# A change to a kernel

A Trainium2 kernel in raw Bass. Each change is traced through the code before it is run; then its result is given, and at the end why.

## The inputs

From the reference program:

~~~python
kernel_name = 'mk_adj_preln_d4_adj_r2_6e7de7'
~~~

The reference program's inputs, by name, type and shape:

~~~text
x: float32 [1354, 256]
adj: float32 [1354, 1354]
L0_gnn_t: float32 [1]
L0_gnn_weight: float32 [256, 256]
L1_gnn_W1: float32 [256, 64]
L1_gnn_W2: float32 [64, 64]
L1_gnn_W3: float32 [256, 64]
L1_gnn_U1: float32 [2, 256, 256]
L1_gnn_U2: float32 [2, 256, 256]
L1_gnn_U3: float32 [2, 256, 256]
L1_gnn_gamma: float32 [256]
L1_gnn_beta: float32 [256]
L2_gnn_Wq: float32 [256, 2048]
L2_gnn_Wk: float32 [256, 2048]
L2_gnn_Wv: float32 [256, 2048]
L2_gnn_Wout: float32 [2048, 256]
L3_gnn_W_sa: float32 [256, 256]
L3_gnn_a_sa: float32 [1, 512]
L3_gnn_W_gcnb: float32 [256, 256]
L3_gnn_b_gcnb: float32 [256]
L3_gnn_Wa: float32 [1, 512]
L3_gnn_ba: float32 [1]
L3_gnn_Wb: float32 [1, 512]
L3_gnn_bb: float32 [1]
~~~

## The kernel

This version passes the check below. Parts that the changes do not touch are left out, as marked.

~~~python
import numpy as np
import concourse.bass as bass
from concourse import mybir
from contextlib import ExitStack
N, D, HEADS, D_ATTN, STEPS = 1354, 256, 8, 64, 2
P = 128
T = -(-N // P)
KD = D // P
ROWS = [min(P, N - t * P) for t in range(T)]
BANK = 512
CHUNKS = [(c * BANK, min(BANK, N - c * BANK)) for c in range(-(-N // BANK))]
QUADS = [range(4 * b, min(4 * b + 4, T)) for b in range(len(CHUNKS))]
LN_EPS = 1e-5
P_NUC = 0.9
MASKED = -1e6
SPAN = float(np.log(N / (1 - P_NUC)) + 0.05)
SEARCH = 24
FAST = (7, 10)
FLOOR = (1 - P_NUC) * 0.999 / N
MINE = (8, 7)
# ... lines 21 to 29 left out
fp16 = mybir.dt.float16
ALU = mybir.AluOpType
ACT = mybir.ActivationFunctionType
AX_X = mybir.AxisListType.X
def graph_layers(nc, x_in, adj, t_gate, W0, W1, W2, W3, U1, U2, U3, gamma, beta, Wq, Wk, Wv, Wout,
                 W_sa, a_sa, W_g, b_g, Wa, ba, Wb, bb, out):
    ctx = ExitStack()
    with ctx:
        def sb(name, cols):
            return ctx.enter_context(nc.sbuf_tensor(name, [P, cols], fp32))
        def sem(name):
            return ctx.enter_context(nc.semaphore(name))
# ... lines 42 to 49 left out
        slot_u = sb("slot_u", 12 * D)
        slot_w = sb("slot_w", 1024)
        slot_r = sb("slot_r", 4 * D + 4 * P)
        ident = sb("ident", P)
# ... lines 54 to 57 left out
        rows_b = slot_b[:, :].rearrange("p (k n) -> p k n", k=T)
# ... lines 59 to 66 left out
        rings = tmp.rearrange("p (r d) -> p r d", r=4)
        q_hi_lo = slot_k[:, 0:N // 2].bitcast(fp16)
        k_hi = slot_k[:, N // 2:N].bitcast(fp16)
        k_lo = slot_k[0:D_ATTN, N:N + N // 2].bitcast(fp16)
# ... lines 71 to 79 stand in the diff
        u3 = slot_u[:, 8 * D:12 * D].rearrange("p (k s d) -> p k s d", k=KD, s=STEPS)
        w0 = slot_w[:, 0:2 * D].rearrange("p (k d) -> p k d", k=KD)
        w1 = slot_k[:, 2048:2176].rearrange("p (k d) -> p k d", k=KD)
        w1T = slot_k[0:D_ATTN, 2176:2432]
# ... lines 84 to 88 left out
        def parts(slot, cols, pattern, **sizes):
            return slot[:, 0:cols].bitcast(fp16).rearrange(pattern, s=2, **sizes)
# ... lines 91 to 134 left out
        top, neg_top, total, goal, low, cand, mass, good = (table(T) for _ in range(8))
        kept, kept_inv, above, cut, quota, cut_inv = (table(T) for _ in range(6))
        reach, equals, listed = table(T), table(T), table(T)
        not_first = table(8 * T).rearrange("p (t s) -> p t s", t=T)
        top8, sum8 = (table(8 * T).rearrange("p (t s) -> p t s", t=T) for _ in range(2))
        ratios, span0, target, signs, excess = table(max(FAST) * T), table(T), table(T), table(T), table(T)
        ones_row, flags, flags_all = table(1), table(2), table(2)
        flags_int = table(2).bitcast(mybir.dt.int32)
        steps = table(SEARCH)
        step_now = table(1)
# ... lines 145 to 147 left out
        psum = ctx.enter_context(nc.psum_tensor("psum", [P, 8 * BANK], fp32))
        def bank(b, w=BANK, rows=P):
            return psum[0:rows, b * BANK:b * BANK + w]
# ... lines 151 to 184 left out
        s_x_pad, s_w_in, s_ident, s_ones, s_not_first = (
            sem(n) for n in ("x_pad", "w_in", "ident", "ones", "not_first"))
# ... lines 187 to 201 left out
        s_logit, s_top, s_exp = sem("logits"), sem("top"), sem("exp")
        s_a_rows, s_kept_inv = sem("a_rows"), sem("kept_inv")
        s_a_tr, s_pt_act, s_pt_dve = sem("a_transposed"), sem("pT_act"), sem("pT_dve")
# ... lines 205 to 212 left out
        s_hinv, s_pv, s_x_add = sem("head_inv"), sem("pv"), sem("x_added")
        s_unbias, s_l3w, s_l3proj, s_l3proj_taken = sem("unbiased"), sem("l3_w"), sem("l3_proj"), sem("l3_proj_taken")
        s_left, s_left_taken = sem("left"), sem("left_taken")
        s_z, s_e, s_edge = sem("z"), sem("edge_exp"), sem("edge")
# ... lines 217 to 231 stand in the diff
        def rows_of(dram, t0, t1):
            return dram[t0 * P:t1 * P, :].rearrange("(t p) d -> p t d", p=P)
        def col_tiles(w):
            return w.rearrange("(k p) d -> p k d", p=P)
        TL, RL = T - 1, ROWS[-1]
# ... lines 237 to 243 left out
        def rows_due(i, n, m):
            passes = 2 * (T - MINE[0])
# ... lines 246 to 248 left out
        kinds = [KEEP] * XA_DONE + [BOTH] * T + [KEEP] * T + [PART] * 2 * T
        def step_freed(n):
            if kinds[n] == PART:
                return s_part, sum(k != KEEP for k in kinds[:n + 1])
# ... lines 253 to 258 stand in the diff
        SPLIT_AT = {t: (t,) for t in range(T - 2)}
        SPLIT_AT.update({T - 2: (9, 10), T - 1: (11,)})
        def piece_of(i):
            return i // (2 * KD), i // 2 % KD, i % 2
        def back_row(m, part, kd):
            return ((m * 2 + part) * KD + kd) * P
        def freed_by(j):
            return ((j + 1) * PIECE - 1) // N
        LAST_ROWS = ((0, 64), (64, RL))
        @block.sync
        def _(sp):
# ... lines 270 to 273 left out
            for r0, r1 in LAST_ROWS:
                sp.dma_start(x[r0:r1, TL, :], x_in[TL * P + r0:TL * P + r1, :]).then_inc(s_x_in[2], 16)
# ... lines 276 to 280 left out
            for r0, r1 in LAST_ROWS:
                sp.dma_start(rows_b[r0:r1, TL, :], adj[TL * P + r0:TL * P + r1, :]).then_inc(s_adj_in[2], 16)
# ... lines 283 to 294 left out
            def store_adjT(b):
                c0, cw = CHUNKS[b]
                sp.wait_ge(s_adjT_act, (6, 11, 17)[b])
                sp.wait_ge(s_adjT_dve, (5, 11, 16)[b])
                sp.dma_start(rows_of(adjT_dram[:, c0:c0 + cw], 0, TL),
                             adjT[:, 0:TL, c0:c0 + cw]).then_inc(s_adjT_out, 16)
                sp.dma_start(adjT_dram[TL * P:N, c0:c0 + cw], adjT[0:RL, TL, c0:c0 + cw]).then_inc(s_adjT_out, 16)
# ... lines 302 to 319 left out
            sp.dma_start(rows_of(y_dram, 0, TL), v[:, 0:TL, :]).then_inc(s_x_out, 16)
            sp.dma_start(y_dram[TL * P:N, :], v[0:RL, TL, :]).then_inc(s_x_out, 16)
# ... lines 322 to 329 left out
            for i in range(PIECES):
# ... lines 331 to 333 left out
                for part in (HI, LO):
                    row = back_row(m, part, kd)
                    sp.dma_start(w_dram[row:row + P, half * PIECE:(half + 1) * PIECE],
                                 piece_parts[i % 2][:, part, :]).then_inc(s_piece_out[i % 2], 16)
# ... lines 338 to 341 left out
            sp.dma_start(h[:, 0:TL, :], rows_of(y_dram, 0, TL)).then_inc(s_x_back, 16)
            sp.dma_start(h[0:RL, TL, :], y_dram[TL * P:N, :]).then_inc(s_x_back, 16)
            for i in range(2):
                sp.wait_ge(s_piece_out[i], 16 * PIECES)
            def weights_back(t):
                sp.wait_ge(s_a_tr, 3 * (T + t) + 3)
                for j in range(PIECES):
                    if freed_by(j) == t:
                        m, part, kd = j // 4, j // 2 % 2, j % 2
                        row = back_row(m, part, kd)
                        sp.dma_start((wk, wq, wv)[m][:, part, kd, :], w_dram[row:row + P, :]).then_inc(s_w_back[m], 16)
# ... lines 353 to 408 left out
        def _(pool):
            chain = [0]
            def link(ins):
                chain[0] += 1
                ins.then_inc(s_pool, 1)
                pool.wait_ge(s_pool, chain[0])
# ... lines 415 to 461 left out
        def _(pe):
# ... lines 463 to 533 left out
            def logits(s, beside):
                pe.wait_ge(s_proj_taken, 6 * (s + 1))
                pe.wait_ge(s_proj_low, 6 * (s + 1))
                for t in range(T):
# ... lines 538 to 540 left out
                    cols = slice(t * P, t * P + ROWS[t])
# ... lines 542 to 555 left out
            def attention_step(s, rhs):
                def product(t):
                    i = T * s + t
                    pe.wait_ge(s_pt_act, i + 1)
                    if s == 0:
                        pe.wait_ge(s_pt_dve, i + 1)
                    dst = bank(step_bank(), D, ROWS[t])
                    for k in range(T):
                        last = nc.tensor.matmul(dst, pT[0:ROWS[k], t % 2, k, 0:ROWS[t]], rhs[0:ROWS[k], k, :],
                                                start=(k == 0), stop=(k == T - 1))
                    step_done(last)
                for t in range(T):
                    pe.wait_ge(s_a_rows, T * s + t + 1)
                    for b, quad in enumerate(QUADS):
                        for i, k in enumerate(quad):
                            last = nc.tensor.transpose(
# ... lines 572 to 584 stand in the diff
            def diffuse(u, w):
                pe.wait_ge(*step_freed(steps_made[0] - 1))
                for t in range(T):
                    dst = bank(step_bank(), D, ROWS[t])
                    for kd in range(KD):
                        nc.tensor.matmul(dst, hT[:, kd, t * P:t * P + ROWS[t]], u[:, kd, 0, :], start=(kd == 0), stop=False)
                    for k in range(T):
                        last = nc.tensor.matmul(dst, adjT[0:ROWS[k], k, t * P:t * P + ROWS[t]], w[0:ROWS[k], k, :],
                                                start=False, stop=(k == T - 1))
                    step_done(last)
            def first_product(dst, kd, c, k):
                c0, cw = CHUNKS[c]
# ... lines 597 to 605 left out
            for kd in range(KD):
                for c, (c0, cw) in enumerate(CHUNKS):
                    if kd or c:
                        dst = bank(step_bank(), cw)
# ... lines 610 to 636 left out
            def project(a, u):
# ... lines 638 to 647 left out
                base = a * N // HEADS
                for i in range(2):
                    c0 = (2 * pair + i) * D + half * P
# ... lines 651 to 681 left out
            def weighted(a, i):
# ... lines 683 to 687 left out
                dst = bank(6 + n % 2, D, ROWS[i])
# ... lines 689 to 743 left out
        def _(act):
# ... lines 745 to 755 left out
            def take_hT(q, quads=range(3), dst=hT):
                for b in quads:
                    c0, cw = CHUNKS[b]
# ... lines 759 to 786 left out
            for t in range(T):
# ... lines 788 to 790 left out
                nc.scalar.activation(junk_a[0:r, :], rows_b[0:r, t, :], ACT.Copy,
                                     accum_out=row_sum[0:r, t:t + 1]).then_inc(s_sums, 1)
                nc.scalar.activation(junk[0:r, :], adjT[0:r, t, :], ACT.Copy,
                                     accum_out=col_sum[0:r, t:t + 1]).then_inc(s_sums, 1)
# ... lines 795 to 807 left out
            def exps(s, beside):
                for t in range(T):
# ... lines 810 to 816 left out
                    nc.scalar.activation(rows_b[0:r, t, :], psum[0:r, b0:b0 + N], ACT.Exp, bias=neg_top[0:r, t:t + 1],
                                         accum_out=total[0:r, t:t + 1]).then_inc(s_exp, 1)
# ... lines 819 to 827 left out
            def share_pass(s, i, n, m):
# ... lines 829 to 833 left out
                nc.scalar.activation(psum[0:r, 3 * m * BANK:3 * m * BANK + N], rows_b[0:r, t, :], func,
                                     bias=cand[0:r, t:t + 1], scale=-1.0,
                                     accum_out=sums[0:r, t:t + 1]).then_inc(s_excess[s], 1)
# ... lines 837 to 844 left out
            def part(src, scale, r):
# ... lines 846 to 858 left out
            def take_rows(n):
# ... lines 860 to 864 left out
                if n < 6:
                    kd, c = divmod(n, len(CHUNKS))
                    c0, cw = CHUNKS[c]
                    nc.scalar.activation(hT[:, kd, c0:c0 + cw], bank(b, cw), ACT.Copy).then_inc(s_step_taken, 1)
# ... lines 869 to 885 left out
            def take_pT(s, t):
# ... lines 887 to 897 left out
                nc.scalar.activation(pT[0:RL, t % 2, TL, 0:r], bank(b0 + 2)[0:RL, 2 * P:2 * P + r],
                                     ACT.Copy).then_inc(s_pt_act, 1)
# ... lines 900 to 958 left out
            for i in range(FAST[1]):
                act.wait_ge(s_cand[1], i + 1)
                for n in range(T - MINE[1]):
# ... lines 962 to 964 left out
                        if cols_taken < 2 * T:
                            take_cols(cols_taken)
                            cols_taken += 1
# ... lines 968 to 979 stand in the diff
                    act.wait_ge(s_tr, 6 * 3 + 2 * b + kd + 1)
                    nc.scalar.activation(hT2[:, HI, kd, c0:c0 + cw], bank(2 * b + kd, cw),
                                         ACT.Copy).then_inc(s_hT_act, 1)
# ... lines 983 to 996 left out
            def exps_of(a, t):
                n, r = a * T + t, ROWS[t]
                act.wait_ge(s_neg, n + 1)
                nc.scalar.activation(logits_of(n, r), logits_of(n, r), ACT.Exp, bias=neg_top[0:r, t:t + 1],
                                     scale=2.0,
                                     accum_out=total[0:r, t:t + 1]).then_inc(s_hexp, 1)
# ... lines 1003 to 1036 left out
            for c, (c0, cw) in enumerate(CHUNKS):
                act.wait_ge(s_left, c + 1)
                nc.scalar.activation(left[:, c0:c0 + cw], bank(c, cw), ACT.Copy).then_inc(s_left_taken, 1)
# ... lines 1040 to 1055 left out
        def _(dve):
            chain = [0]
            def link(ins):
                chain[0] += 1
                ins.then_inc(s_dve, 1)
                dve.wait_ge(s_dve, chain[0])
            def norm_var(ready, count, tiles=ALL):
                dve.wait_ge(ready, count)
# ... lines 1064 to 1069 left out
                nc.vector.tensor_scalar(var_eps[:, tiles], mean_var[:, tiles, 1], LN_EPS, None,
                                        ALU.add).then_inc(s_ln_var, 1)
# ... lines 1072 to 1076 left out
            def norm_coef(tiles):
                norm_inv(tiles)
                nc.vector.scalar_tensor_tensor(out=nmean[:, tiles], in0=mean_var[:, tiles, 0], scalar=-1.0,
                                               in1=rstd[:, tiles], op0=ALU.mult, op1=ALU.mult).then_inc(s_ln_coef, 1)
            def take_hT(q, quads=range(3), dst=hT):
                for b in quads:
                    c0, cw = CHUNKS[b]
                    dve.wait_ge(s_tr, 6 * q + 2 * b + 1)
                    nc.vector.tensor_copy(dst[:, 0, c0:c0 + cw], bank(2 * b, cw)).then_inc(s_hT_dve, 1)
# ... lines 1086 to 1101 left out
            def bias_tile(t):
# ... lines 1103 to 1109 left out
                nc.vector.tensor_tensor(bias_here[0:r, :], bias_here[0:r, :], rows_b[0:r, t, :],
                                        ALU.add).then_inc(s_bias_dve, 1)
# ... lines 1112 to 1119 left out
            for t in range(T):
                r = ROWS[t]
                dve.wait_ge(s_mix0, t + 1)
                nc.vector.scalar_tensor_tensor(out=x[0:r, t, :], in0=bank(t % 8, D, r), scalar=ts[0:r, :],
                                               in1=x[0:r, t, :], op0=ALU.mult, op1=ALU.add).then_inc(s_x0, 1)
# ... lines 1125 to 1137 left out
            def add_self(k):
                r = ROWS[k]
                dst = adjT[0:r, k, k * P:k * P + r]
                nc.vector.tensor_tensor(dst, dst, ident[0:r, 0:r], ALU.add).then_inc(s_s_ready, 1)
            def inverse_sums():
# ... lines 1143 to 1147 left out
                nc.vector.reciprocal(col_inv, col_sum).then_inc(s_inv, 1)
            def split_low(i):
                dve.wait_ge(s_w_hi, i + 1)
                nc.vector.scalar_tensor_tensor(out=piece_parts[i % 2][:, LO, :], in0=piece_in[i % 2], scalar=W_SCALE,
                                               in1=piece_parts[i % 2][:, HI, :], op0=ALU.mult,
                                               op1=ALU.subtract).then_inc(s_w_lo, 1)
            def take_low(s):
                for first, rows, dst, high in ((0, slice(D_ATTN, P), q_hi_lo[D_ATTN:P, :], q_hi_lo[D_ATTN:P, :]),
                                               (3, slice(0, D_ATTN), k_lo, k_hi[0:D_ATTN, :])):
                    for c, (c0, cw) in enumerate(CHUNKS):
                        dve.wait_ge(s_proj_taken, 6 * s + first + c + 1)
                        nc.vector.tensor_tensor(dst[:, c0:c0 + cw], bank(first + c, cw)[rows, :], high[:, c0:c0 + cw],
                                                ALU.subtract).then_inc(s_proj_low, 1)
            def tops(s, beside):
                for t in range(T):
                    beside(t)
                    r = ROWS[t]
                    dve.wait_ge(s_logit, T * s + t + 1)
                    b0 = 3 * (t % 2) * BANK
# ... lines 1167 to 1186 stand in the diff
                    for t in range(mine):
                        r = ROWS[t]
                        if t >= 2:
                            dve.wait_ge(done, base + (n + t - 1))
                        nc.vector.scalar_tensor_tensor(
                            out=(junk, junk_a)[t % 2][0:r, :], in0=rows_b[0:r, t, :], scalar=cand[0:r, t:t + 1],
                            in1=rows_b[0:r, t, :], op0=ALU.is_gt, op1=ALU.mult,
                            accum_out=mass[0:r, t:t + 1]).then_inc(done, 1)
                    n += mine
                    if mine < T:
                        hers = slice(mine, T)
                        dve.wait_ge(s_excess[s], i * (2 * (T - mine)) + 2 * (T - mine))
                        nc.vector.scalar_tensor_tensor(out=signs[:, hers], in0=signs[:, hers], scalar=float(N),
                                                       in1=cand[:, hers], op0=ALU.add, op1=ALU.mult).then_inc(done, 1)
                        dve.wait_ge(done, base + (n + 1))
                        nc.vector.scalar_tensor_tensor(out=mass[:, hers], in0=signs[:, hers], scalar=-0.5,
                                                       in1=excess[:, hers], op0=ALU.mult, op1=ALU.add).then_inc(done, 1)
                        n += 2
                    dve.wait_ge(done, base + n)
                    nc.vector.tensor_tensor(good, mass, target, ALU.is_ge).then_inc(done, 1)
                    dve.wait_ge(done, base + (n + 1))
                    nc.vector.tensor_tensor(good, good, cand, ALU.mult).then_inc(done, 1)
# ... lines 1209 to 1253 stand in the diff
                link(nc.vector.reduce_sum(equals, sum8, AX_X))
                link(nc.vector.scalar_tensor_tensor(out=equals, in0=sum8[:, :, 7], scalar=float(N), in1=equals,
                                                    op0=ALU.mult, op1=ALU.add))
                link(nc.vector.tensor_scalar(above, goal, 1 - 1e-6, None, ALU.mult))
                link(flag(0, reach, above, ALU.is_lt))
                flag(1, equals, quota, ALU.is_ge).then_inc(s_flags, 1)
            def count_equals(t, equals_to, unequal_at, then):
                r = ROWS[t]
                then(nc.vector.tensor_tensor_scan(equals_to[0:r, :], ones_row[0:r, :].broadcast_to([r, N]),
                                                  unequal_at[0:r, :], 0.0, ALU.add, ALU.subtract))
            def drop_ties(t, side_at, equals_at, then):
                r = ROWS[t]
                then(nc.vector.scalar_tensor_tensor(
                    out=side_at[0:r, :], in0=equals_at[0:r, :], scalar=quota[0:r, t:t + 1],
                    in1=side_at[0:r, :], op0=ALU.is_ge, op1=ALU.add))
            def sides_here(t, side_to, unequal_to, then):
# ... lines 1270 to 1287 stand in the diff
                    n[0] += 1
# ... lines 1289 to 1354 stand in the diff
                            out=rows_b[0:r, t, :], in0=side[0:r, t, :], scalar=0.0, in1=rows_b[0:r, t, :],
                            op0=ALU.is_le, op1=ALU.mult, accum_out=kept[0:r, t:t + 1]).then_inc(s_a_rows, 1)
                    else:
                        nc.vector.scalar_tensor_tensor(
                            out=rows_b[0:r, t, :], in0=rows_b[0:r, t, :], scalar=cut[0:r, t:t + 1],
                            in1=rows_b[0:r, t, :], op0=ALU.is_ge, op1=ALU.mult,
                            accum_out=kept[0:r, t:t + 1]).then_inc(s_a_rows, 1)
                    dve.wait_ge(s_a_rows, T * s + t + 1)
                    dve.wait_ge(s_a_rows, T * s + t + 1)
                    nc.vector.reciprocal(kept_inv[0:r, t:t + 1], kept[0:r, t:t + 1]).then_inc(s_kept_inv, 1)
                def norm_sum(b):
                    norm_var(s_y_add, 3 * T + range(T)[GROUPS[b]][-1] + 1, GROUPS[b])
                def norm_back(b):
                    tiles = range(T)[GROUPS[b]]
                    dve.wait_ge(s_gb_in, 32)
                    for t in tiles:
                        last = nc.vector.scalar_tensor_tensor(out=x[:, t, :], in0=x[:, t, :], scalar=mean_var[:, t, 0:1],
                                                              in1=gamma_b, op0=ALU.subtract, op1=ALU.mult)
                    link(last)
                    norm_inv(GROUPS[b])
                    dve.wait_ge(s_x_back, 32)
                    for t in tiles:
                        r = ROWS[t]
                        nc.vector.scalar_tensor_tensor(out=x[0:r, t, :], in0=x[0:r, t, :], scalar=rstd[0:r, t:t + 1],
                                                       in1=h[0:r, t, :], op0=ALU.mult,
# ... lines 1380 to 1387 stand in the diff
                        norm_coef(GROUPS[b])
                    norm_sum(2)
                    norm_back(2)
# ... lines 1391 to 1395 left out
                keep(0)
                for t in range(T):
                    if t + 1 < T:
                        keep(t + 1)
# ... lines 1400 to 1405 left out
                        split_low(i)
            take_low(0)
            dve.wait_ge(s_adjT_out, 16 * 6)
# ... lines 1409 to 1420 stand in the diff
                    dve.wait_ge(s_hT_act, 9 + 2 * b + kd + 1)
                    nc.vector.tensor_tensor(hT2[:, LO, kd, c0:c0 + cw], bank(2 * b + kd, cw),
                                            hT2[:, HI, kd, c0:c0 + cw], ALU.subtract).then_inc(s_hT_dve, 1)
            for home in att16:
                nc.vector.memset(home[:, :, N:T * P], 0.0)
            def split_wout(a):
                dve.wait_ge(s_wout_hi, a + 1)
                nc.vector.scalar_tensor_tensor(out=wout[:, LO, :, :], in0=wout_in, scalar=W_SCALE,
                                               in1=wout[:, HI, :, :], op0=ALU.mult,
                                               op1=ALU.subtract).then_inc(s_wout_lo, 1)
            def take_units(a, units):
                for u in units:
                    dve.wait_ge(s_hproj_act, a * UNITS + u + 1)
                    nc.vector.scalar_tensor_tensor(
                        out=unit_cols(LO, a, u), in0=unit_psum(a, u), scalar=UNSCALE[unit_of(a, u)[0]],
                        in1=unit_cols(HI, a, u), op0=ALU.mult, op1=ALU.subtract).then_inc(s_hproj_dve, 1)
            def take_vw(a, pairs):
                for j in pairs:
                    dve.wait_ge(s_vw_act, a * NP + j + 1)
                    nc.vector.scalar_tensor_tensor(
                        out=vw_rows(LO, j), in0=vw_bank(j), scalar=1 / W_SCALE, in1=vw_rows(HI, j),
                        op0=ALU.mult, op1=ALU.subtract).then_inc(s_vw_dve, 1)
            def add_bias(a, t):
                n, r = a * T + t, ROWS[t]
                dve.wait_ge(s_qk, n + 1)
                nc.vector.tensor_tensor_reduce(out=logits_of(n, r), in0=logits_of(n, r), in1=bias[0:r, t, :],
                                               scale=1.0, scalar=-3.0e38, op0=ALU.add, op1=ALU.max,
                                               accum_out=top[0:r, t:t + 1]).then_inc(s_biased, 1)
                dve.wait_ge(s_biased, n + 1)
                nc.vector.tensor_scalar(neg_top[0:r, t:t + 1], top[0:r, t:t + 1], -2.0, LOG_P_SCALE,
                                        ALU.mult, ALU.add).then_inc(s_neg, 1)
            def low_of(a, t):
                n, r = a * T + t, ROWS[t]
                dve.wait_ge(s_hexp, n + 1)
                nc.vector.reciprocal(kept_inv[0:r, t:t + 1], total[0:r, t:t + 1]).then_inc(s_hinv, 1)
# ... lines 1456 to 1462 left out
                nc.vector.tensor_tensor(att16[n % 2][0:r, LO, 0:N], logits_of(n, r), att16[n % 2][0:r, HI, 0:N],
                                        ALU.subtract).then_inc(s_att_lo, 1)
            def add_head(a, i):
# ... lines 1466 to 1470 left out
                nc.vector.scalar_tensor_tensor(out=x[0:r, i, :], in0=bank(6 + n % 2, D, r),
                                               scalar=kept_inv[0:r, i:i + 1], in1=x[0:r, i, :],
                                               op0=ALU.mult, op1=ALU.add).then_inc(s_x_add, 1)
# ... lines 1474 to 1593 left out
~~~

## The check

Each version is built for the chip and then run in the instruction-level simulator with its race detector on. The run must end, and the outputs must be finite and agree with the reference within bounds. A version can fail by a data race, a semaphore race, a deadlock, NaN or inf, wrong values, a read of memory that it has not written, or a refusal by the build. The simulator fills memory that was never written with NaN and refuses most reads of bytes that still belong to an earlier tile. The race detector takes semaphore waits and drains, with what follows from them, as order. Queue order serves between TensorE's matmuls and transposes, except in the row-tile case below; on another engine it does not order a compute instruction's write after an earlier compute instruction's read, whatever the distance. It also counts as data races, when nothing orders them, two engines on one PSUM bank and 32-partition quadrant, reads included; two matmuls from different row tiles of one tiling mode into one bank and quadrant; and two Pool instructions in which different Q7 cores both read or both write the same 16 partitions, the cores being counted from each operand's start partition. A wait on an engine's compute instruction covers its earlier compute instructions. Most reads of SBUF or PSUM bytes last written under another tensor's name are refused, padding included.

## Change 1, to the kernel above

~~~diff
--- before.py
+++ after.py
@@ -71,9 +71,11 @@
         junk = slot_p[:, 0:N]
         junk_a = slot_p[:, N:2 * N]
         spare = slot_k[:, 0:2 * N].bitcast(fp16).rearrange("p (i n) -> p i n", i=4)
-        unequal = spare[:, 0:2, :]
+        unequal = spare
         ranks = slot_a[:, :].bitcast(fp16).rearrange("p (t s n) -> p t s n", t=T, s=2)
         side, equal_sums = ranks[:, :, 0, :], ranks[:, :, 1, :]
+        unequal_on = slot_u[:, N:N + N // 2].bitcast(fp16)
+        search_home = (junk, slot_u[:, 0:N])
         side_0, equal_sums_0 = spare[:, 2, :], slot_r[:, 0:N // 2].bitcast(fp16)
         u1 = slot_u[:, 0:4 * D].rearrange("p (k s d) -> p k s d", k=KD, s=STEPS)
         u2 = slot_u[:, 4 * D:8 * D].rearrange("p (k s d) -> p k s d", k=KD, s=STEPS)
@@ -217,15 +219,15 @@
         s_conv, s_conv_taken, s_gate = sem("conv"), sem("conv_taken"), sem("gate")
         s_gat, s_mixed, s_sig, s_done = sem("gat"), sem("mixed"), sem("sigmoid"), sem("done")
         s_dve, s_pool = sem("dve_chain"), sem("pool_chain")
-        s_halve, s_cut, s_halve_on, s_cut_on, s_tied = (
-            [sem(f"{n}_step{i}") for i in range(STEPS)] for n in ("halve", "cut", "halve_on", "cut_on", "tied"))
+        s_halve, s_cut = ([sem(f"{n}_step{i}") for i in range(STEPS)] for n in ("halve", "cut"))
+        s_halve_on, s_cut_on, s_tied = (
+            [sem(f"{n}_{i}") for i in ("step0", "step1_first", "step1_second")] for n in ("halve_on", "cut_on", "tied"))
         s_listed, s_side, s_counted = sem("cut_listed"), sem("side_of_cut"), sem("equals_counted")
         s_span, s_ratio = sem("span"), sem("ratio")
         s_cand, s_excess = ([sem(f"{n}_step{i}") for i in range(STEPS)] for n in ("cand", "excess"))
         s_flags, s_flags_tr = sem("flags"), sem("flags_transposed")
         s_x_final, s_hg = sem("x_final"), sem("hg")
         s_att_hi, s_att_lo = sem("attention_hi"), sem("attention_lo")
-        s_target = [sem(f"target_step{i}") for i in range(STEPS)]
         s_adjT_out, s_adjT_back = sem("adjT_out"), [sem(f"adjT_back{k}") for k in range(T)]
         s_beta = sem("beta_added")
         block = ctx.enter_context(nc.Block())
@@ -253,6 +255,8 @@
             return s_step_taken, sum(k != PART for k in kinds[:n + 1])
         ALL = slice(0, T)
         QUAD_TILES = [slice(quad[0], quad[-1] + 1) for quad in QUADS]
+        KNOWN_TILES = (range(0, 7), range(7, T))
+        FLAG_BANK = {1: 2, 2: 5}
         GROUPS = [slice(0, 4), slice(4, 8), slice(8, T - 1), slice(T - 1, T)]
         POOL_BIAS = 8
         PIECES = 3 * KD * 2
@@ -572,13 +576,20 @@
                                 bank(3 * (t % 2) + b)[0:ROWS[k], i * P:i * P + ROWS[t]],
                                 rows_b[0:ROWS[t], t, k * P:k * P + ROWS[k]], ident[0:ROWS[t], 0:ROWS[t]])
                         last.then_inc(s_a_tr, 1)
+                    if s and t == KNOWN_TILES[0][-1]:
+                        pe.wait_ge(s_pt_act, T + t)
+                        any_row(2)
                     if t:
                         product(t - 1)
                 product(T - 1)
-            def any_row(s):
-                pe.wait_ge(s_flags, s + 1)
-                for part in range(2):
-                    last = nc.tensor.transpose(bank(0)[0:1, part * P:(part + 1) * P], flags[:, part:part + 1], ident[:, :])
+            def any_row(n):
+                pe.wait_ge(s_flags, n + 1)
+                if n == 0:
+                    for part in range(2):
+                        last = nc.tensor.transpose(bank(0)[0:1, part * P:(part + 1) * P], flags[:, part:part + 1],
+                                                   ident[:, :])
+                else:
+                    last = nc.tensor.transpose(bank(FLAG_BANK[n])[0:1, 3 * P:4 * P], flags[:, 0:1], ident[:, :])
                 last.then_inc(s_flags_tr, 1)
             def weighted_rows(u, t):
                 step_done(times_hT(bank(step_bank(), D, ROWS[t]), u[:, :, 1, :], t))
@@ -968,12 +979,12 @@
             act.wait_ge(s_listed, 1)
             for t in range(T):
                 r = ROWS[t]
-                if t >= 2:
-                    act.wait_ge(s_counted, t - 1)
+                if t >= 4:
+                    act.wait_ge(s_counted, t - 3)
                 nc.scalar.activation(side[0:r, t, :], rows_b[0:r, t, :], ACT.Sign, bias=cut[0:r, t:t + 1],
                                      scale=-1.0).then_inc(s_side, 1)
                 act.wait_ge(s_side, 2 * t + 1)
-                nc.scalar.activation(unequal[0:r, t % 2, :], side[0:r, t, :], ACT.Square).then_inc(s_side, 1)
+                nc.scalar.activation(unequal[0:r, t % 4, :], side[0:r, t, :], ACT.Square).then_inc(s_side, 1)
             attention(1)
             for b, (c0, cw) in enumerate(CHUNKS):
                 for kd in range(KD):
@@ -1167,20 +1178,13 @@
                     link(nc.vector.reduce_max(top[0:r, t:t + 1], psum[0:r, b0:b0 + N], AX_X))
                     nc.vector.tensor_scalar(neg_top[0:r, t:t + 1], top[0:r, t:t + 1], -1.0, None,
                                             ALU.mult).then_inc(s_top, 1)
-            def halve(s, count, first, mine, done):
-                per = mine + (4 if first is None else 5) + (2 if mine < T else 0)
+            def halve(s, count, mine, done):
+                per = mine + 4 + (2 if mine < T else 0)
                 with dve.Fori(0, count) as i:
                     base = i * per
                     n = 0
-                    if first is None:
-                        nc.vector.tensor_tensor(cand, low, ratios[:, bass.ds(i * T, T)], ALU.mult).then_inc(done, 1)
-                        n += 1
-                    else:
-                        nc.vector.tensor_copy(step_now, steps[:, bass.ds(i + first, 1)]).then_inc(done, 1)
-                        dve.wait_ge(done, base + 1)
-                        nc.vector.scalar_tensor_tensor(out=cand, in0=low, scalar=step_now, in1=low,
-                                                       op0=ALU.mult, op1=ALU.add).then_inc(done, 1)
-                        n += 2
+                    nc.vector.tensor_tensor(cand, low, ratios[:, bass.ds(i * T, T)], ALU.mult).then_inc(done, 1)
+                    n += 1
                     dve.wait_ge(done, base + n)
                     if mine < T:
                         dve.sem_inc(s_cand[s], 1)
@@ -1209,45 +1213,71 @@
                     dve.wait_ge(done, base + (n + 2))
                     nc.vector.tensor_tensor(low, low, good, ALU.max).then_inc(done, 1)
                     dve.wait_ge(done, base + (n + 3))
-            def threshold(upper, done):
-                n = [0]
-                def then(ins):
-                    n[0] += 1
-                    ins.then_inc(done, 1)
-                    dve.wait_ge(done, n[0])
-                upper(then)
-                for t in range(T):
+            def halve_on(s, tiles, done):
+                cols = slice(tiles[0], tiles[-1] + 1)
+                home = search_home[s]
+                per = len(tiles) + 5
+                with dve.Fori(0, SEARCH - FAST[s]) as i:
+                    base = i * per
+                    nc.vector.tensor_copy(step_now, steps[:, bass.ds(i + FAST[s], 1)]).then_inc(done, 1)
+                    dve.wait_ge(done, base + 1)
+                    nc.vector.scalar_tensor_tensor(out=cand[:, cols], in0=low[:, cols], scalar=step_now, in1=low[:, cols],
+                                                   op0=ALU.mult, op1=ALU.add).then_inc(done, 1)
+                    for k, t in enumerate(tiles):
+                        r = ROWS[t]
+                        dve.wait_ge(done, base + (2 + k))
+                        nc.vector.scalar_tensor_tensor(
+                            out=home[0:r, :], in0=rows_b[0:r, t, :], scalar=cand[0:r, t:t + 1], in1=rows_b[0:r, t, :],
+                            op0=ALU.is_gt, op1=ALU.mult, accum_out=mass[0:r, t:t + 1]).then_inc(done, 1)
+                    n = 2 + len(tiles)
+                    dve.wait_ge(done, base + n)
+                    nc.vector.tensor_tensor(good[:, cols], mass[:, cols], goal[:, cols], ALU.is_ge).then_inc(done, 1)
+                    dve.wait_ge(done, base + (n + 1))
+                    nc.vector.tensor_tensor(good[:, cols], good[:, cols], cand[:, cols], ALU.mult).then_inc(done, 1)
+                    dve.wait_ge(done, base + (n + 2))
+                    nc.vector.tensor_tensor(low[:, cols], low[:, cols], good[:, cols], ALU.max).then_inc(done, 1)
+                    dve.wait_ge(done, base + (n + 3))
+            def threshold(then, tiles, homes):
+                for t in tiles:
                     r = ROWS[t]
-                    part = (junk, junk_a)[t % 2]
+                    part = homes[t % len(homes)]
                     then(nc.vector.scalar_tensor_tensor(
                         out=part[0:r, :], in0=rows_b[0:r, t, :], scalar=cand[0:r, t:t + 1], in1=rows_b[0:r, t, :],
                         op0=ALU.is_le, op1=ALU.mult, accum_out=mass[0:r, t:t + 1]))
                     then(nc.vector.max(top8[0:r, t, :], part[0:r, :]))
-                then(nc.vector.tensor_tensor(above, total, mass, ALU.subtract))
-                wide = [P, T, 8]
-                then(nc.vector.tensor_tensor_scan(sum8.rearrange("p t s -> p (t s)"),
-                                                  not_first.rearrange("p t s -> p (t s)"),
-                                                  top8.rearrange("p t s -> p (t s)"), 0.0, ALU.mult, ALU.add))
-                then(nc.vector.tensor_tensor(sum8, sum8, above.unsqueeze(2).broadcast_to(wide), ALU.add))
-                then(nc.vector.tensor_copy(reach, sum8[:, :, 7]))
-                then(nc.vector.tensor_tensor(sum8, sum8, goal.unsqueeze(2).broadcast_to(wide), ALU.is_ge))
-                then(nc.vector.tensor_tensor(sum8, sum8, top8, ALU.mult))
-                then(nc.vector.reduce_max(cut, sum8, AX_X))
-                then(nc.vector.tensor_tensor(cut, cut, top8[:, :, 7], ALU.max))
-                then(nc.vector.tensor_tensor(sum8, top8, cut.unsqueeze(2).broadcast_to(wide), ALU.is_gt))
-                then(nc.vector.tensor_tensor(sum8, sum8, top8, ALU.mult))
-                then(nc.vector.reduce_sum(good, sum8, AX_X))
-                then(nc.vector.tensor_tensor(listed, above, good, ALU.add))
-                then(nc.vector.tensor_tensor(quota, goal, listed, ALU.subtract))
-                then(nc.vector.tensor_tensor(quota, quota, cut, ALU.add))
-                then(nc.vector.reciprocal(cut_inv, cut))
-                then(nc.vector.tensor_tensor(quota, quota, cut_inv, ALU.mult))
-                then(nc.vector.scalar_tensor_tensor(out=good, in0=quota, scalar=1.0, in1=cand, op0=ALU.is_lt, op1=ALU.mult))
-                then(nc.vector.tensor_tensor(cut, cut, good, ALU.max))
-            def flag(part, held, limit, op):
+                cols = slice(tiles[0], tiles[-1] + 1)
+                wide = [P, len(tiles), 8]
+                above_, total_, mass_, listed_, good_, goal_, quota_, cut_, cand_, cut_inv_ = (
+                    table_[:, cols] for table_ in (above, total, mass, listed, good, goal, quota, cut, cand, cut_inv))
+                sum8_, top8_ = sum8[:, cols, :], top8[:, cols, :]
+                then(nc.vector.tensor_tensor(above_, total_, mass_, ALU.subtract))
+                then(nc.vector.tensor_tensor_scan(sum8_.rearrange("p t s -> p (t s)"),
+                                                  not_first[:, cols, :].rearrange("p t s -> p (t s)"),
+                                                  top8_.rearrange("p t s -> p (t s)"), 0.0, ALU.mult, ALU.add))
+                then(nc.vector.tensor_tensor(sum8_, sum8_, above_.unsqueeze(2).broadcast_to(wide), ALU.add))
+                then(nc.vector.tensor_copy(reach[:, cols], sum8_[:, :, 7]))
+                then(nc.vector.tensor_tensor(sum8_, sum8_, goal_.unsqueeze(2).broadcast_to(wide), ALU.is_ge))
+                then(nc.vector.tensor_tensor(sum8_, sum8_, top8_, ALU.mult))
+                then(nc.vector.reduce_max(cut_, sum8_, AX_X))
+                then(nc.vector.tensor_tensor(cut_, cut_, top8_[:, :, 7], ALU.max))
+                then(nc.vector.tensor_tensor(sum8_, top8_, cut_.unsqueeze(2).broadcast_to(wide), ALU.is_gt))
+                then(nc.vector.tensor_tensor(sum8_, sum8_, top8_, ALU.mult))
+                then(nc.vector.reduce_sum(good_, sum8_, AX_X))
+                then(nc.vector.tensor_tensor(listed_, above_, good_, ALU.add))
+                then(nc.vector.tensor_tensor(quota_, goal_, listed_, ALU.subtract))
+                then(nc.vector.tensor_tensor(quota_, quota_, cut_, ALU.add))
+                then(nc.vector.reciprocal(cut_inv_, cut_))
+                then(nc.vector.tensor_tensor(quota_, quota_, cut_inv_, ALU.mult))
+                then(nc.vector.scalar_tensor_tensor(out=good_, in0=quota_, scalar=1.0, in1=cand_,
+                                                    op0=ALU.is_lt, op1=ALU.mult))
+                then(nc.vector.tensor_tensor(cut_, cut_, good_, ALU.max))
+            def flag(part, held, limit, op, tiles=range(T)):
                 link(nc.vector.memset(good, 0.0))
-                nc.vector.tensor_tensor(good[:, 0:TL], held[:, 0:TL], limit[:, 0:TL], op)
-                link(nc.vector.tensor_tensor(good[0:RL, TL:T], held[0:RL, TL:T], limit[0:RL, TL:T], op))
+                c0, c1 = tiles[0], min(tiles[-1] + 1, TL)
+                last = nc.vector.tensor_tensor(good[:, c0:c1], held[:, c0:c1], limit[:, c0:c1], op)
+                if tiles[-1] == TL:
+                    last = nc.vector.tensor_tensor(good[0:RL, TL:T], held[0:RL, TL:T], limit[0:RL, TL:T], op)
+                link(last)
                 return nc.vector.reduce_max(flags[:, part:part + 1], good, AX_X)
             def flags_of_list():
                 link(nc.vector.tensor_tensor(sum8, top8, cut.unsqueeze(2).broadcast_to([P, T, 8]), ALU.is_equal))
@@ -1270,18 +1300,22 @@
                 r = ROWS[t]
                 for dst, op in ((unequal_to, ALU.is_gt), (side_to, ALU.is_lt)):
                     then(nc.vector.scalar_tensor_tensor(
-                        out=(junk, junk_a)[op == ALU.is_lt][0:r, :], in0=rows_b[0:r, t, :], scalar=cut[0:r, t:t + 1],
+                        out=dst[0:r, :], in0=rows_b[0:r, t, :], scalar=cut[0:r, t:t + 1],
                         in1=ones_row[0:r, :].broadcast_to([r, N]), op0=op, op1=ALU.mult))
-                then(nc.vector.tensor_tensor(side_to[0:r, :], junk_a[0:r, :], junk[0:r, :], ALU.subtract))
+                then(nc.vector.tensor_tensor(side_to[0:r, :], side_to[0:r, :], unequal_to[0:r, :], ALU.subtract))
                 then(nc.vector.tensor_tensor(unequal_to[0:r, :], side_to[0:r, :], side_to[0:r, :], ALU.mult))
-            def flags_of_counts():
+            def flags_of_counts(tiles):
+                c0, c1 = tiles[0], min(tiles[-1] + 1, TL)
+                cols = slice(c0, tiles[-1] + 1)
                 equal_count = equal_sums[:, :, N - 1]
                 link(nc.vector.memset(reach, 0.0))
-                nc.vector.tensor_tensor(reach[:, 0:TL], equal_count[:, 0:TL], cut[:, 0:TL], ALU.mult)
-                link(nc.vector.tensor_tensor(reach[0:RL, TL:T], equal_count[0:RL, TL:T], cut[0:RL, TL:T], ALU.mult))
-                link(nc.vector.tensor_tensor(reach, reach, listed, ALU.add))
-                link(nc.vector.tensor_scalar(equals, goal, 1 - 1e-6, None, ALU.mult))
-                flag(0, reach, equals, ALU.is_lt).then_inc(s_flags, 1)
+                last = nc.vector.tensor_tensor(reach[:, c0:c1], equal_count[:, c0:c1], cut[:, c0:c1], ALU.mult)
+                if tiles[-1] == TL:
+                    last = nc.vector.tensor_tensor(reach[0:RL, TL:T], equal_count[0:RL, TL:T], cut[0:RL, TL:T], ALU.mult)
+                link(last)
+                link(nc.vector.tensor_tensor(reach[:, cols], reach[:, cols], listed[:, cols], ALU.add))
+                link(nc.vector.tensor_scalar(equals[:, cols], goal[:, cols], 1 - 1e-6, None, ALU.mult))
+                flag(0, reach, equals, ALU.is_lt, tiles).then_inc(s_flags, 1)
             def chain_of(done):
                 n = [0]
                 def then(ins):
@@ -1289,66 +1323,72 @@
                     ins.then_inc(done, 1)
                     dve.wait_ge(done, n[0])
                 return then
-            def any_flag(cols, then):
-                then(nc.vector.reduce_max(flags_all[0:1, 0:1], bank(0, cols, 1), AX_X))
+            def any_flag(flags_row, then):
+                then(nc.vector.reduce_max(flags_all[0:1, 0:1], flags_row, AX_X))
                 then(nc.vector.tensor_copy(flags_int[0:1, 0:1], flags_all[0:1, 0:1]))
                 return dve.value_load(flags_int[0:1, 0:1], min_val=0, max_val=1)
-            def search_on(s):
-                nc.vector.tensor_copy(target, goal).then_inc(s_target[s], 1)
-                dve.wait_ge(s_target[s], 1)
-                halve(s, SEARCH - FAST[s], FAST[s], T, s_halve_on[s])
-                threshold(lambda then: then(nc.vector.tensor_scalar(
-                    cand, low, float(np.exp(SPAN / 2.0 ** SEARCH) * (1 + 2e-6)), None, ALU.mult)), s_cut_on[s])
+            def search_on(s, n, tiles):
+                halve_on(s, tiles, s_halve_on[n])
+                then = chain_of(s_cut_on[n])
+                cols = slice(tiles[0], tiles[-1] + 1)
+                then(nc.vector.tensor_scalar(cand[:, cols], low[:, cols], float(np.exp(SPAN / 2.0 ** SEARCH) * (1 + 2e-6)),
+                                             None, ALU.mult))
+                threshold(then, tiles, (search_home[s],))
             def search(s):
                 dve.wait_ge(s_exp, T * (s + 1))
                 link(nc.vector.tensor_scalar(goal, total, P_NUC, None, ALU.mult))
                 link(nc.vector.tensor_scalar(low, total, FLOOR, None, ALU.mult))
                 nc.vector.reciprocal(span0, low).then_inc(s_span, 1)
                 link(nc.vector.tensor_copy(target, goal))
-                if MINE[s] < T:
-                    hers = slice(MINE[s], T)
-                    link(nc.vector.tensor_tensor(target[:, hers], goal[:, hers], total[:, hers], ALU.subtract))
+                hers = slice(MINE[s], T)
+                link(nc.vector.tensor_tensor(target[:, hers], goal[:, hers], total[:, hers], ALU.subtract))
                 dve.wait_ge(s_ratio, sum(FAST[:s + 1]))
-                halve(s, FAST[s], None, MINE[s], s_halve[s])
-                threshold(lambda then: then(nc.vector.scalar_tensor_tensor(
+                halve(s, FAST[s], MINE[s], s_halve[s])
+                then = chain_of(s_cut[s])
+                then(nc.vector.scalar_tensor_tensor(
                     out=cand, in0=low, scalar=1 + 2e-5, in1=ratios[:, (FAST[s] - 1) * T:FAST[s] * T],
-                    op0=ALU.mult, op1=ALU.mult)), s_cut[s])
-                if s == 0:
-                    flags_of_list()
-                else:
-                    dve.sem_inc(s_listed, 1)
+                    op0=ALU.mult, op1=ALU.mult))
+                threshold(then, range(T), (junk, junk_a))
+            def known_from_list():
+                flags_of_list()
+                dve.wait_ge(s_flags_tr, 1)
+                some = any_flag(bank(0, 2 * P, 1), link)
+                with dve.If(some > 0):
+                    then = chain_of(s_tied[0])
+                    lower = any_flag(bank(0, P, 1), then)
+                    with dve.If(lower > 0):
+                        search_on(0, 0, range(T))
                     for t in range(T):
-                        dve.wait_ge(s_side, 2 * t + 2)
-                        count_equals(t, equal_sums[:, t, :], unequal[:, t % 2, :], lambda ins: ins.then_inc(s_counted, 1))
-                    dve.wait_ge(s_counted, T)
-                    flags_of_counts()
-                    drop_ties(0, side[:, 0, :], equal_sums[:, 0, :], link)
-                dve.wait_ge(s_flags_tr, s + 1)
-                some = any_flag((1, 2)[s == 0] * P, link)
-                with dve.If(some > 0):
-                    then = chain_of(s_tied[s])
-                    if s == 0:
-                        lower = any_flag(P, then)
-                        with dve.If(lower > 0):
-                            search_on(s)
-                        for t in range(T):
-                            sides_here(t, side_0, unequal[:, 0, :], then)
-                            count_equals(t, equal_sums_0, unequal[:, 0, :], then)
-                            drop_ties(t, side_0, equal_sums_0, then)
-                            r = ROWS[t]
-                            then(nc.vector.scalar_tensor_tensor(
-                                out=rows_b[0:r, t, :], in0=side_0[0:r, :], scalar=0.0, in1=rows_b[0:r, t, :],
-                                op0=ALU.is_le, op1=ALU.mult))
-                    else:
-                        search_on(s)
-                        for t in range(T):
-                            sides_here(t, side[:, t, :], unequal[:, t % 2, :], then)
-                            count_equals(t, equal_sums[:, t, :], unequal[:, t % 2, :], then)
-                        drop_ties(0, side[:, 0, :], equal_sums[:, 0, :], then)
+                        sides_here(t, side_0, unequal[:, 0, :], then)
+                        count_equals(t, equal_sums_0, unequal[:, 0, :], then)
+                        drop_ties(t, side_0, equal_sums_0, then)
+                        r = ROWS[t]
+                        then(nc.vector.scalar_tensor_tensor(
+                            out=rows_b[0:r, t, :], in0=side_0[0:r, :], scalar=0.0, in1=rows_b[0:r, t, :],
+                            op0=ALU.is_le, op1=ALU.mult))
+            def known_from_counts(n):
+                tiles = KNOWN_TILES[n]
+                for t in tiles:
+                    dve.wait_ge(s_side, 2 * t + 2)
+                    count_equals(t, equal_sums[:, t, :], unequal[:, t % 4, :], lambda ins: ins.then_inc(s_counted, 1))
+                dve.wait_ge(s_counted, tiles[-1] + 1)
+                flags_of_counts(tiles)
+                t = tiles[0]
+                drop_ties(t, side[:, t, :], equal_sums[:, t, :], link)
+                dve.wait_ge(s_flags_tr, n + 2)
+                lower = any_flag(bank(FLAG_BANK[n + 1], 4 * P, 1)[:, 3 * P:4 * P], link)
+                with dve.If(lower > 0):
+                    search_on(1, n + 1, tiles)
+                    then = chain_of(s_tied[n + 1])
+                    for t in tiles:
+                        sides_here(t, side[:, t, :], unequal_on, then)
+                        count_equals(t, equal_sums[:, t, :], unequal_on, then)
+                    t = tiles[0]
+                    drop_ties(t, side[:, t, :], equal_sums[:, t, :], then)
             def attention(s):
                 def keep(t):
                     r = ROWS[t]
-                    if s and t:
+                    if s and t not in (tiles[0] for tiles in KNOWN_TILES):
                         drop_ties(t, side[:, t, :], equal_sums[:, t, :], link)
                     if s:
                         nc.vector.scalar_tensor_tensor(
@@ -1380,8 +1420,10 @@
                                                        op1=ALU.add).then_inc(s_x_final, 1)
                     norm_var(s_x_final, tiles[-1] + 1, GROUPS[b])
                 if s:
-                    for t in range(T):
-                        keep(t)
+                    for n, tiles in enumerate(KNOWN_TILES):
+                        known_from_counts(n)
+                        for t in tiles:
+                            keep(t)
                     for b in range(2):
                         norm_sum(b)
                         norm_back(b)
@@ -1409,12 +1451,14 @@
             tops(0, add_self)
             inverse_sums()
             search(0)
+            known_from_list()
             attention(0)
             dve.wait_ge(s_y_add, T)
             take_hT(2, dst=xaT)
             take_low(1)
             tops(1, lambda t: None)
             search(1)
+            dve.sem_inc(s_listed, 1)
             attention(1)
             for b, (c0, cw) in enumerate(CHUNKS):
                 for kd in range(KD):
~~~

### Trace

1. Hunks in order.
 - `unequal` becomes all four fp16 slots of `spare` (slot_k). New views are `unequal_on` (slot_u 1354..2031) and `search_home` (junk, slot_u 0..1354).
 - `s_halve_on`, `s_cut_on` and `s_tied` go from two semaphores to three each, and the two `s_target` go: one semaphore more in all.
 - `KNOWN_TILES` is 0..6 and 7..10; `FLAG_BANK` is banks 2 and 5.
 - PE: `any_row(2)` sits inside step 1's tile 6; rows 1 and 2 go to columns 384..511.
 - ACT: the side loop uses slot t % 4 and waits `s_counted` t-3.
 - DVE: `halve` is trimmed; `halve_on` is new; `threshold`, `flag`, `flags_of_counts` and `search_on` take tiles. `sides_here` writes its outputs directly.
 - DVE: `search` is split from `known_from_list` and `known_from_counts`; `keep` is interleaved with them.

2. Sizes: T = 11, the last ROWS is 74, TL = 10, and QUADS are 0-3, 4-7, 8-10. `spare` was already a view of 2N = 2708 fp32 columns, so slot 3 (2031..2708) exists. Does slot 3 hit something live? It overlaps `w1` (2048..2176) and `w1T` (2176..2432) on slot_k. The uses of `w1` are in lines left out. The slot is first written by ACT after `act.wait_ge(s_listed, 1)`, that is after `search(1)`, when step 1's projections and logits are consumed. No printed line reads `w1` afterwards, so no fault is shown, though this stays open.

3. ACT's ring. Tiles 0..3 run without a wait. Tile 4 reuses slot 0 after `s_counted` 1, which is `count_equals(0)`. Tile 7 reuses slot 3 after count 4, and tile 10 reuses slot 2 after count 7. Each wait names the reader of tile t-4. The Square waits for `s_side` 2t+1, and DVE waits for 2t+2.

4. Can ACT stall while DVE is in the first group? DVE's group 0 increments `s_counted` to 7, and ACT's last need is 7. ACT therefore finishes all eleven sides without group 1, then enters `attention(1)`. DVE's group 1 waits for `s_side` 16..22, all supplied.

5. PE against DVE at tile 6. DVE runs keep(0)..keep(6), taking `s_a_rows` to 18, then group 1's counts, and `flags_of_counts` raises `s_flags` to 3. The flag increments are one in `flags_of_list` and one in each group: 1, 2, 3. PE at t=6 waits `s_a_rows` 11+6+1 = 18, transposes into banks 0..2, then waits `s_pt_act` 17 and `s_flags` 3. Is count 17 reachable? It is tile 5's pT, whose transposes PE issued one trip earlier. product(4) was issued at t=5 as well. product(5) itself needs `i + 1` = 17 too. DVE then waits `s_flags_tr` 3 = n + 2, which PE gives. No cycle forms.

6. Bank 5. Tile 5 uses banks 3..5, and its last take is ACT's, with step 1 needing no `s_pt_dve`. The wait for 17 therefore puts ACT's reads before the flag transpose. The transpose writes row 0, columns 384..511, and DVE reads exactly `[:, 3 * P:4 * P]`. PE's next write to bank 5 is tile 7's, behind `s_a_rows` 19; keep(7) comes after `any_flag`. Meanwhile ACT reads tile 6 from banks 0..2. product(5) goes to a `step_bank()`, whose body is left out; tile transposes occupy 0..5 in the same loop, so it must be elsewhere. The bank and quadrant conflict is closed.

7. Bank 2 for row 1. ACT's share passes write banks 0..2 or 3..5. DVE waited `s_excess` for them in `halve`, before any `s_flags` 2. Tile 0's transposes need `s_a_rows` 12, after the flag read. `any_row(1)` is called in a left-out line that the diff leaves alone, and its argument still means row 1.

8. flags WAR: group 1's `reduce_max` into `flags[:, 0:1]` follows DVE's own wait for `s_flags_tr` 2, so PE has read the previous value. `good` is cleared for group 1 after several `link` waits, which cover the earlier reduce.

9. Group limits. For tiles 0..6, c0 = 0, c1 = 7 and there is no tail instruction. For tiles 7..10, c0 = 7, c1 = 10 and the tail is 0:74 of column 10. `reach` and `good` are zeroed first, so the other group's columns give 0 flags. `equal_count[:, c0:c1]` touches only its own group, so slot_a tiles 0..6, perhaps refilled by adjT after their keep, are not read.

10. rows_b: ACT's Sign reads tiles 7..10 while DVE keeps 0..6, which are different bytes. `weights_back(t)` fills only regions freed by transposed tiles. Group 1's optional search reads `rows_b[0:r, t, :]` for t ≥ 7 only.
 - `cut`: group 0's search writes columns 0..6, whose Sign reads precede `s_side` 14. ACT may still be reading columns 7..10, which are disjoint bytes. Group 1's write follows `s_side` 22.

11. Does anything overwrite `unequal` slots 3, 0, 1, 2 (tiles 7..10) while attention(1) already runs? pT writes belong to the attention scratch, and the searches in this phase were moved off junk to slot_u. The homes of `tmp` and the pieces are in left-out lines; the printed lines show no writer of slot_k there.

12. `halve_on` counts: copy 1, cand 2, tiles up to 2+len, then three more, so per = len + 5. For 7 tiles per = 12, for 4 it is 9, for 11 it is 16. The first tile waits base+2, the second base+3, and a single `home` is serialised by these waits. The loop's last wait is base+n+3 = base+per. The trimmed `halve` counts 1 + mine + 2 + 3 = mine + 6, matching `mine + 4 + 2`.

13. `search_home[1]` and `unequal_on` end at column 2031, below `u3` at 2048, but cover `u1` and part of `u2`. Are those weights read later? PE's calls with them are left out, and through these two views the bytes are written only in the `If(lower > 0)` branch. `goal` replaces `target` in `halve_on`; the old `search_on` copied goal into `target` first, so the comparison is the same.

14. `threshold` on slices: `sum8[:, 7:11, :]` merges to 32 contiguous columns, and `not_first` is sliced alike, so the scan still resets at each tile. Top-8 reads `part` after its `then` wait. In `sides_here`, is_gt goes to `unequal_to` and is_lt to `side_to`. The subtraction gives +1 below and -1 above the cut, and the square marks inequality; every value is exact in fp16.

15. Ties: `drop_ties` runs for tiles 0 and 7 in `known_from_counts`, and `keep` skips exactly those and does the others. In a taken branch side[t0] is rebuilt before its second drop. No tile is dropped twice or missed.

16. Semaphores: each of the three `s_tied`, `s_cut_on` and `s_halve_on` serves one block run at most once, counting from 0. `link` stays outside the conditional blocks, so `s_dve` does not depend on the branch. `s_listed` is raised after `threshold`'s last wait. The net growth is one semaphore; the total cannot be formed.

17. Weighing: no printed line gives a race, cycle or wrong range. The riskiest new access is the flag row in bank 5 amid the transposes, closed by `pe.wait_ge(s_pt_act, T + t)` and by keep(7) following `any_flag`. What remains rests on unseen tenants of slot_k and slot_u. The forecast is a pass.

Verdict before the run: it passes the check (chance of passing: 77 in 100).

### Result

The version passed the check. It also gave the right result on a Trainium2 chip.

## Why change 1 passed

A near version failed with a data race:

~~~text
PsumBankConflict: PSUM bank conflict (core 0): Activation READ(psum) and the earlier PE WRITE(psum) both use PSUM bank 2, partitions 0-31, and nothing orders them: the earlier instruction is PE instruction #1286 and engine Activation is only synchronized with PE instructions through #1285.
Prior Instruction I-2483 :  PE Matmult wait:S[flags]>=3 out=[dt.float32@psum_set+1408:[[4096, 1], [1, 128]]] in=[dt.float32@ident_set:[[128, 128], [1, 128]], dt.float32@small_set+782:[[864, 128], [1, 1]]] start_tensor_calc=True stop_tensor_calc=True is_transpose=True tile_size=(128, 32) tile_position=(0, 0)  update:S[flags_transposed]++1
[cut]
~~~

From that version to this one:

~~~diff
--- before.py
+++ after.py
@@ -257,4 +257,5 @@
         QUAD_TILES = [slice(quad[0], quad[-1] + 1) for quad in QUADS]
         KNOWN_TILES = (range(0, 7), range(7, T))
+        FLAG_BANK = {1: 2, 2: 5}
         GROUPS = [slice(0, 4), slice(4, 8), slice(8, T - 1), slice(T - 1, T)]
         POOL_BIAS = 8
@@ -577,4 +578,5 @@
                         last.then_inc(s_a_tr, 1)
                     if s and t == KNOWN_TILES[0][-1]:
+                        pe.wait_ge(s_pt_act, T + t)
                         any_row(2)
                     if t:
@@ -588,5 +590,5 @@
                                                    ident[:, :])
                 else:
-                    last = nc.tensor.transpose(bank(2)[0:1, 3 * P:4 * P], flags[:, 0:1], ident[:, :])
+                    last = nc.tensor.transpose(bank(FLAG_BANK[n])[0:1, 3 * P:4 * P], flags[:, 0:1], ident[:, :])
                 last.then_inc(s_flags_tr, 1)
             def weighted_rows(u, t):
@@ -1375,5 +1377,5 @@
                 drop_ties(t, side[:, t, :], equal_sums[:, t, :], link)
                 dve.wait_ge(s_flags_tr, n + 2)
-                lower = any_flag(bank(2, 4 * P, 1)[:, 3 * P:4 * P], link)
+                lower = any_flag(bank(FLAG_BANK[n + 1], 4 * P, 1)[:, 3 * P:4 * P], link)
                 with dve.If(lower > 0):
                     search_on(1, n + 1, tiles)
~~~

The fragile place is the second group's flag row, which TensorE transposes in the middle of step 1's attention. At t = 6, TensorE has just put tile 6's transposes in banks 0..2, and ScalarE may be reading them. The near version wrote the row to `bank(2)`. The message names that write, waiting `S[flags]>=3` at psum offset 1408 = 2·512 + 384. It says Activation is synchronized only through #1285, likely tile 6's last transpose before #1286.

Disjoint columns do not help. The deciding rule, in the message and in the Trainium skill's PSUM page, is that two engines may not be unordered on one bank and 32-partition quadrant, whatever the address.

Here `FLAG_BANK = {1: 2, 2: 5}` sends the row to bank 5, whose last user was tile 5. `pe.wait_ge(s_pt_act, T + t)` waits for 17, which is tile 5's last take, so ScalarE's reads of bank 5 are over. Bank 5 without that wait was not run. Tile 7 rewrites bank 5 only after `s_a_rows` reaches 19, and `keep(7)` follows `any_flag` on VectorE. The wait adds no cycle, since 17 is tile 5's pT, whose transposes TensorE issued one trip earlier. Row 1 stays in bank 2 safely, because tile 0's step 1 transposes need `s_a_rows` 12, which comes after the row is read.

The trace in hindsight. The forecast was right. Steps 5 and 6 decided it: 11 + 6 = 17 is tile 5's pT, the same count `product(5)` needs, and it closes both the deadlock and the bank 5 conflict. Steps 2, 11 and 13 rested on left-out lines about `slot_k` and `slot_u`, and step 6 inferred the banks of `step_bank()`. Step 7 took the place of `any_row(1)` from an unprinted line. The pass settles the `slot_k` doubt for the run schedule. It settles `slot_u` only if the `If(lower > 0)` branch was taken, which the result does not show.

To carry over. When a small TensorE write is inserted into a loop that alternates PSUM banks, check which engine may still be reading its bank and quadrant, not its columns. Name the wait that ends that read, and confirm that the wait needs nothing issued later.
